# A change to a kernel

A Trainium2 kernel in raw Bass for eight cores. Each change is traced through the code before it is run; then its result is given, and at the end why.

## The inputs

From the reference program:

~~~python
kernel_name = 'mk_seq_preln_d1_jaxref_2048_0dc755'
~~~

The reference program's inputs, by name, type and shape, before any split over the cores:

~~~text
L0_attn_x: float32 [2, 4096, 2048]
L0_attn_wq: float32 [2048, 2048]
L0_attn_wk: float32 [2048, 512]
L0_attn_wv: float32 [2048, 512]
L0_attn_wo: float32 [2048, 2048]
L0_ffn_w_gate: float32 [8192, 2048]
L0_ffn_w_up: float32 [8192, 2048]
L0_ffn_w_down: float32 [2048, 8192]
~~~

## The kernel

This version passes the check below. Parts that the changes do not touch are left out, as marked.

~~~python
import numpy as np
from contextlib import ExitStack
import concourse.bass as bass
import concourse.mybir as mybir
from concourse.bass_utils import run_bass_kernel_spmd
from concourse.alu_op_type import AluOpType as OP
F32 = mybir.dt.float32
BF16 = mybir.dt.bfloat16
I32 = mybir.dt.int32
AF = mybir.ActivationFunctionType
AX = mybir.AxisListType.X
B, T, DM = 2, 4096, 2048
# ... lines 13 to 16 left out
KCH = DM // 128
# ... lines 18 to 21 left out
NTOK = 1024
NT = NTOK // 128
def build_nc():
    nc = bass.Bass("TRN2", target_bir_lowering=False)
    ctx = ExitStack()
    TE, VE, SE, SY, GP = nc.tensor, nc.vector, nc.scalar, nc.sync, nc.gpsimd
    def dram(name, shape, dt, kind):
        return nc.dram_tensor(name, shape, dt, kind=kind).ap()
    d_xq = dram("xq_rows", [NTOK, DM], F32, "ExternalInput")
    d_xkv = dram("x_kv", [T, DM], F32, "ExternalInput")
# ... lines 32 to 42 left out
    d_out = dram("out", [NTOK, DM], F32, "ExternalOutput")
    d_h = dram("h_spill", [FI // 128, 128, NTOK], F32, "Internal")
    d_rsp = dram("res_spill", [NTOK, DM], F32, "Internal")
# ... lines 46 to 49 left out
    def sem(name):
        return ctx.enter_context(nc.semaphore(name))
    def sb(stack, name, shape, dt):
        return stack.enter_context(nc.sbuf_tensor(name, shape, dt))
    def ps(stack, name, shape, dt):
        return stack.enter_context(nc.psum_tensor(name, shape, dt))
    def place(name, off, shape, dt):
        with ExitStack() as stack:
            if off:
                sb(stack, name + "_below", [128, off // 2], BF16)
            return sb(stack, name, shape, dt)
    K = 1024
    pbar = sem("pbar")
    bars = [0]
    def barrier():
        bars[0] += 5
        TE.drain().then_inc(pbar, 1)
        VE.drain().then_inc(pbar, 1)
        SE.drain().then_inc(pbar, 1)
        GP.drain().then_inc(pbar, 1)
        SY.drain().then_inc(pbar, 1)
        TE.wait_ge(pbar, bars[0])
        VE.wait_ge(pbar, bars[0])
        SE.wait_ge(pbar, bars[0])
        GP.wait_ge(pbar, bars[0])
        SY.wait_ge(pbar, bars[0])
    ident_s = sb(ctx, "ident_s", [128, 128], BF16)
    identf_s = sb(ctx, "identf_s", [128, 128], F32)
    eps_s = sb(ctx, "eps_s", [128, 1], F32)
    wacc = sb(ctx, "wacc", [128, 240], F32)
    wsml = sb(ctx, "wsml", [128, 16], F32)
# ... lines 81 to 88 stand in the diff
        SE.dma_start(out=buf[:, (a % 2) * 2048:(a % 2 + 1) * 2048],
                     in_=abs_src[a]).then_inc(abs_in[a % 2], 16)
    def abs_sum(a, buf, end):
        sl = buf[:, (a % 2) * 2048:(a % 2 + 1) * 2048]
        SE.wait_ge(abs_in[a % 2], 16 * (a // 2 + 1))
        SE.activation(sl, sl, AF.Abs, accum_out=wacc[:, a:a + 1]).then_inc(abs_done, 1)
# ... lines 95 to 101 stand in the diff
    first_group = [groups.index((ci, 0)) for ci in range(NCI)] + [NG]
    tiles_in = [[] for _ in range(NG)]
    loads_in = [[] for _ in range(NG)]
    blocks_in = [[] for _ in range(NG)]
    spread_after = {}
    for ci in range(1, NCI):
        f = first_group[ci - 1]
        at = 5 if ci == 1 else f
        spread_after[at] = ci
        for t in range(4):
            tiles_in[1 + t if ci == 1 else f - 4 + t].append(4 * ci + t)
            loads_in[at + (0, 0, 3, 4)[t]].append(4 * ci + t)
            blocks_in[at + (2, 3, 5, 6)[t]].append(4 * ci + t)
    tile_order = (7, 0, 6, 1, 5, 2, 4, 3)
    last_order = (3, 2, 1, 0, 4, 5, 6, 7)
    units = [(g, i) for g in range(KVH) for i in (tile_order if g < KVH - 1 else last_order)]
    steps = [(u, g, i, c) for u, (g, i) in enumerate(units) for c in range(i + 1)]
    NS = len(steps)
    first_step, last_step = {}, {}
    for s, (u, g, i, c) in enumerate(steps):
        first_step.setdefault(u, s)
        last_step[u] = s
    GSTEPS = NS // KVH
    LE, LT = 8, 10
    RING = 11
    passes = [(half, ob) for half in range(2) for ob in range(4)]
# ... lines 128 to 137 left out
    at_o = {n: m for m, (kind, n) in enumerate(staged) if kind == "o"}
    at_f = {n: m for m, (kind, n) in enumerate(staged) if kind == "f"}
    at_d = {n: m for m, (kind, n) in enumerate(staged) if kind == "d"}
# ... lines 141 to 146 left out
    def stages():
        stp = ExitStack()
        x_sb = place("x_sb", 0, [128, DM], F32)
# ... lines 150 to 152 left out
        x_first = place("x_first", 56 * K, [128, 4 * DM], F32)
# ... lines 154 to 193 left out
        def item_dst(i, x):
            kind, n = items[i]
            if kind == "q":
# ... lines 197 to 201 left out
        def tile_rows(j):
            return d_xq[j * 128:(j + 1) * 128, :] if j < 8 else d_xkv[(j - 8) * 128:(j - 7) * 128, :]
        def sync_p():
            def load_x(j):
                if j < 4:
                    SY.dma_start(out=x_first[:, j * DM:(j + 1) * DM],
                                 in_=tile_rows(j)).then_inc(xf_in[j], 16)
                    return
                for e in (2 * j, 2 * j + 1):
                    if e >= 10:
                        SY.wait_ge(x_free, e - 9)
                    SY.dma_start(out=x_sb[:, (e % 2) * 1024:(e % 2 + 1) * 1024],
                                 in_=tile_rows(j)[:, (e % 2) * 1024:(e % 2 + 1) * 1024]
                                 ).then_inc(x_in[e % 2], 16)
# ... lines 216 to 222 left out
            def load_w(i):
                kind, n = items[i]
                if i >= 3:
                    SY.wait_ge(w_lo, i - 2)
                src = d_wq[n % 16] if kind == "q" else (d_wk, d_wv)[n // 4][n % 4]
                SY.dma_start(out=item_src(i), in_=src).then_inc(w_in[i % 3], 16)
            def store(g):
                ci, gi = groups[g]
                SY.wait_ge(p_lo, g + 1)
                for x in range(2):
                    if ci < 2:
                        dst = d_q[x][gi, :, ci * 512:(ci + 1) * 512]
                    elif gi < 4:
# ... lines 236 to 242 left out
            load_x(0)
            load_x(1)
            SY.dma_start(out=identf_s[:, :], in_=d_identf).then_inc(s_cst, 16)
            SY.dma_start(out=ident_s[:, :], in_=d_ident).then_inc(s_cst, 16)
            load_x(2)
            load_x(3)
# ... lines 249 to 254 left out
            load_x(4)
            for g in range(NG):
# ... lines 257 to 262 left out
                if g + 1 < NG:
                    for j in tiles_in[g + 1]:
                        if j > 4:
                            load_x(j)
# ... lines 267 to 291 left out
        def tensor_p():
# ... lines 293 to 306 left out
            for g, (ci, gi) in enumerate(groups):
                if ci < 2:
                    TE.wait_ge(w_lo, item_of_q[g] + 1)
                elif g == 32:
# ... lines 311 to 348 left out
        def scalar_p():
# ... lines 350 to 364 left out
            def weight_hi(i):
                kind, n = items[i]
                SE.wait_ge(w_in[i % 3], 16 * (i // 3 + 1))
                if kind == "q" and n >= 2:
# ... lines 369 to 380 left out
            for g in range(NG):
# ... lines 382 to 387 left out
                if g == abs_first:
                    SE.wait_ge(w_lo, len(items))
                    abs_load(0, wf)
                    abs_load(1, wf)
                if abs_first < g < NG - 3 and abs_next < ABS_P:
                    abs_sum(abs_next, wf, ABS_P)
# ... lines 394 to 401 left out
                if abs_first < g < NG - 3 and g % 2 == 0 and abs_next < ABS_P:
                    abs_sum(abs_next, wf, ABS_P)
                    abs_next += 1
            assert abs_next == ABS_P
        def vector_p():
            def stats(j):
                c = 24 * (j % 2)
                for e in (2 * j, 2 * j + 1):
                    if j < 4:
                        VE.wait_ge(xf_in[j], 16)
                        x = x_first[:, j * DM:(j + 1) * DM]
# ... lines 413 to 478 left out
                ci = n // 4
                if n in (2, 3):
                    GP.wait_ge(tf_in[n - 2], 16)
                else:
                    GP.wait_ge(t_in[n % 2], 16 * (n // 2 if n >= 4 else 1))
                if n % 4 == 0 or n == 2:
                    GP.wait_ge(m_copied, ci + 1)
                x = by_token(block_src(n))
                GP.tensor_tensor(x, x, mean_b[:, :].unsqueeze(1).to_broadcast([128, 4, 512]),
                                 op=OP.subtract).then_inc(y_sub, 1)
        stp.close()
        st = ExitStack()
        kb = [[place(f"kb{x}{i}", o * K, [128, T], BF16) for i, o in enumerate(oo)]
              for x, oo in (("h", (0, 40)), ("l", (8, 48)))]
        qb = [place(f"qb{x}", o * K, [128, 3 * 512], BF16) for x, o in (("h", 16), ("l", 19))]
        mask_s = place("mask_s", 22 * K, [128, CH], BF16)
        cm = place("cm", 23 * K, [128, 16 * 4], F32)
        nb = place("nb", 23 * K + 256, [128, 2 * 4], F32)
        dn = place("dn", 23 * K + 288, [128, 2 * 32], F32)
        ds = place("ds", 23 * K + 544, [128, 4], F32)
        rd = place("rd", 23 * K + 576, [128, 2 * 4], F32)
        vb = [[place(f"vb{x}{i}", o * K, [128, T], BF16) for i, o in enumerate(oo)]
              for x, oo in (("h", (24, 168)), ("l", (32, 176)))]
        s_ring = place("s_ring", 56 * K, [128, RING * 2048], F32)
        of = place("of", 144 * K, [128, 512], F32)
        rbs = place("rbs", 146 * K, [128, 512], F32)
# ... lines 505 to 517 stand in the diff
        a_t, a_hi, a_lo, a_v = sem("a_t"), sem("a_hi"), sem("a_lo"), sem("a_v")
        s_rd, s_r, s_rb, s_of = sem("s_rd"), sem("s_r"), sem("s_rb"), sem("s_of")
# ... lines 520 to 527 stand in the diff
        def load_k(g):
            if g >= 2:
                SY.wait_ge(s_done, 4 * GSTEPS * (g - 1))
            for x in range(2):
                SY.dma_start(out=kb[x][g % 2][:, :], in_=d_k[x][g]).then_inc(k_in[g % 2], 16)
        def load_v(g, lo, hi):
            if g >= 2:
                SY.wait_ge(a_v, 4 * GSTEPS * (g - 1))
            for x in range(2):
                SY.dma_start(out=vb[x][g % 2][:, lo * 128:hi * 128].rearrange("p (k c) -> p k c", c=128),
                             in_=d_v[x][g][:, lo:hi, :]).then_inc(v_in[g % 2], 16)
        def load_q(u):
            g, i = units[u]
            if u >= 3:
                SY.wait_ge(s_done, 4 * (last_step[u - 3] + 1))
            for x in range(2):
                SY.dma_start(out=qb[x][:, (u % 3) * 512:(u % 3 + 1) * 512].rearrange(
                                 "p (h c) -> p h c", h=4),
                             in_=d_q[x][4 * g:4 * g + 4, :, i * 128:(i + 1) * 128].rearrange(
                                 "h p c -> p h c")).then_inc(q_in[u % 3], 16)
        def store_o(u):
            g, i = units[u]
            SY.wait_ge(s_ol, u + 1)
# ... lines 551 to 572 stand in the diff
                    if n == last_step[u] + LT + 3:
                        store_o(u)
                for g in range(2, KVH):
                    if n == GSTEPS * (g - 1) + LT + 2:
# ... lines 577 to 594 stand in the diff
                e = 4 * s + r
                if r == 0 and c == 0:
                    TE.wait_ge(q_in[u % 3], 32 * (u // 3 + 1))
                    if s % GSTEPS == 0:
                        TE.wait_ge(k_in[g % 2], 32 * (g // 2 + 1))
                if e >= 3:
                    TE.wait_ge(s_cp, e - 2)
                qc = slice((u % 3) * 512 + r * 128, (u % 3) * 512 + (r + 1) * 128)
                kc = slice(c * 512, (c + 1) * 512)
                kh, kl = kb[0][g % 2][:, kc], kb[1][g % 2][:, kc]
                out = sp[e % 3][:, :]
                if c == i:
                    TE.matmul(out, ident_s[:, :], mask_s[:, :], start=True, stop=False)
                TE.matmul(out, qb[0][:, qc], kh, start=(c < i), stop=False)
                TE.matmul(out, qb[0][:, qc], kl, start=False, stop=False)
                TE.matmul(out, qb[1][:, qc], kh, start=False, stop=True).then_inc(s_done, 1)
            def turn(s, r):
                e = 4 * s + r
                if e == 0:
                    TE.wait_ge(p_lo, NG)
                if r == 0:
                    TE.wait_ge(s_x, 4 * (s + 1))
                if e >= 2:
                    TE.wait_ge(a_lo, e - 1)
                for h in range(4):
                    o = (s % RING) * 2048 + h * 512 + r * 128
                    t = TE.transpose(tp[e % 2][:, h * 128:(h + 1) * 128], s_ring[:, o:o + 128],
                                     identf_s[:, :])
                t.then_inc(a_t, 1)
# ... lines 624 to 654 left out
            for n in range(END):
                for r in range(4):
                    if n < NS:
                        scores(n, r)
                    if 0 <= n - LT < NS:
                        turn(n - LT, r)
                    e = 4 * (n - LT) + r - 2
                    if 0 <= e < 4 * NS:
                        values(e)
                if NS + 2 <= n < NS + 10:
                    project(n - NS - 2)
        def vector_a():
            def take(s, r):
# ... lines 668 to 671 left out
                VE.wait_ge(s_done, e + 1)
                if s >= RING and r == 0:
                    VE.wait_ge(a_t, 4 * (s - RING + 1))
                if c > 0:
                    VE.wait_ge(s_cp, e - 3)
                prev = (cm[:, ((s - 1) % 16) * 4 + r:((s - 1) % 16) * 4 + r + 1] if c > 0 else NEG)
                VE.tensor_scalar(ring(s, r), sp[e % 3][:, :], 1.0, prev, op0=OP.mult,
                                 op1=OP.max, accum_out=acc).then_inc(s_cp, 1)
            def p_low(e):
                c = slice((e % 4) * 512, (e % 4 + 1) * 512)
                VE.wait_ge(a_hi, e + 1)
                VE.tensor_tensor(pt[1][:, c], tp[e % 2][:, :], pt[0][:, c],
                                 op=OP.subtract).then_inc(a_lo, 1)
            def denom(u):
                n = units[u][1] + 1
                VE.wait_ge(s_x, 4 * (last_step[u] + 1))
                o = (u % 2) * 32
                VE.reduce_sum(ds[:, :], dn[:, o:o + 4 * n].rearrange("p (c h) -> p h c", h=4),
                              axis=AX)
                VE.drain()
                if u >= 2:
                    VE.wait_ge(s_r, u - 1)
                VE.reciprocal(rd[:, (u % 2) * 4:(u % 2 + 1) * 4], ds[:, :]).then_inc(s_rd, 1)
            def scale_o(u):
                VE.wait_ge(s_rb, u + 1)
                if u >= 1:
# ... lines 698 to 708 stand in the diff
                        denom(u)
                for r in range(4):
                    if n < NS:
# ... lines 712 to 720 stand in the diff
                if n in (NS + 1, NS + 4, NS + 7):
                    second((n - NS) // 3)
        def scalar_a():
            def expo(s, r):
                u, g, i, c = steps[s]
                SE.wait_ge(s_nb, u + 1)
                k = (u % 2) * 32 + c * 4 + r
                SE.activation(ring(s, r), ring(s, r), AF.Exp,
                              bias=nb[:, (u % 2) * 4 + r:(u % 2) * 4 + r + 1], scale=SCALE,
                              accum_out=dn[:, k:k + 1]).then_inc(s_x, 1)
            def p_high(e):
                SE.wait_ge(a_t, e + 1)
                if e >= 4:
                    SE.wait_ge(a_v, e - 3)
                SE.copy(pt[0][:, (e % 4) * 512:(e % 4 + 1) * 512],
                        tp[e % 2][:, :]).then_inc(a_hi, 1)
            def r_copy(u):
                SE.wait_ge(s_r, u + 1)
                if u >= 1:
                    SE.wait_ge(s_of, u)
                SE.copy(rbs[:, :], rp[:, :]).then_inc(s_rb, 1)
            def o_high(u):
                SE.wait_ge(s_of, u + 1)
                if u >= 2:
                    SE.wait_ge(st_o[u % 2], 32 * (u // 2))
                SE.copy(ob[0][:, (u % 2) * 512:(u % 2 + 1) * 512], of[:, :]).then_inc(s_oh, 1)
            a = ABS_P
            SE.wait_ge(abs_done, ABS_P)
            abs_load(a, ab)
            abs_load(a + 1, ab)
            for n in range(END):
                for r in range(4):
                    if 0 <= n - LE < NS:
                        expo(n - LE, r)
                    if 0 <= n - LT < NS:
                        p_high(4 * (n - LT) + r)
                    for u in range(len(units)):
                        if r == 2 and n == last_step[u] + LT + 1:
                            r_copy(u)
                        if r == 0 and n == last_step[u] + LT + 2:
# ... lines 761 to 767 stand in the diff
        def gpsimd_a():
            for n in range(END):
                for u in range(len(units)):
                    if n == last_step[u]:
                        s = last_step[u]
                        GP.wait_ge(s_cp, 4 * (s + 1))
                        if u >= 2:
                            GP.wait_ge(s_x, 4 * (last_step[u - 2] + 1))
                        GP.tensor_scalar(nb[:, (u % 2) * 4:(u % 2 + 1) * 4],
                                         cm[:, (s % 16) * 4:(s % 16 + 1) * 4], -SCALE, None,
                                         op0=OP.mult).then_inc(s_nb, 1)
                    if n == last_step[u] + LT + 2:
                        GP.wait_ge(s_oh, u + 1)
                        c = slice((u % 2) * 512, (u % 2 + 1) * 512)
                        GP.tensor_tensor(ob[1][:, c], of[:, :], ob[0][:, c],
                                         op=OP.subtract).then_inc(s_ol, 1)
        st.close()
        stf = ExitStack()
        wf0, wf1, wf2 = [place(f"wf_{i}", o * K, [128, 2048], F32) for i, o in enumerate((152, 160, 192))]
        sg3 = place("sg3", 144 * K, [128, 2 * 2048], BF16)
        xqt0 = place("xqt0", 128 * K, [128, KCH * 512], BF16)
        xqr = place("xqr", 120 * K, [128, 2 * 2048], BF16)
        xsg = place("xsg", 16 * K, [128, NTOK], F32)
        fbn6 = place("f_bn6", 204 * K, [128, 8 * 24], F32)
        sm = place("f_sm", 204 * K + 768, [128, 160], F32)
        asum = place("asum", 204 * K + 1408, [128, 8], F32)
        onef = place("onef", 204 * K + 1440, [128, 128], F32)
        x1 = [place(f"x1_{i}", o * K, [128, 4 * DM], F32) for i, o in enumerate((56, 88))]
# ... lines 796 to 801 stand in the diff
        xqt1 = place("xqt1", 40 * K, [128, KCH * 512], BF16)
        wf34 = place("wf34", 168 * K, [128, 2 * 2048], F32)
        h_abs = place("h_abs", 88 * K, [128, 2 * 512], F32)
        ad = place("ad", 92 * K, [128, 2 * 2048], F32)
        tg = place("tg", 184 * K, [128, 3 * 512], F32)
        hb = [place(f"hb{i}", o * K, [128, 512], F32) for i, o in enumerate((190, 200, 202))]
        hmx = place("hmx", 20 * K, [128, NTOK], F32)
        hf = place("hf", 0, [128, 4 * NTOK], F32)
        hfi = place("hfi", 0, [128, 4 * NTOK], I32)
        ro = place("ro", 0, [128, 8 * 512], F32)
        hx = place("hx", 128 * K, [128, 4 * NTOK], F32)
        hxi = place("hxi", 128 * K, [128, 4 * NTOK], I32)
        rrb = place("rrb", 88 * K, [128, NTOK], F32)
        wd = place("wd", 92 * K, [128, 6 * 2048], BF16)
        hq = [place(f"hq{o}", o * K, [128, n * NTOK], BF16)
              for o, n in ((56, 16), (116, 2), (24, 8), (40, 8), (168, 8), (184, 4), (200, 2), (20, 2),
                           (128, 8), (120, 4), (16, 2))]
        hq_at = [(t, k * NTOK) for t, n in zip(hq, (16, 2, 8, 8, 8, 4, 2, 2, 8, 4, 2)) for k in range(n)]
        wq_t, xqt = [wq0, wq1], [xqt0, xqt1]
        alias = ExitStack()
        tr = [ps(alias, f"ftr{i}", [128, 1024], BF16) for i in range(2)]
        alias.close()
        alias = ExitStack()
        ps(alias, "scp_below", [128, 512], F32)
        scp = ps(alias, "scp", [128, 4], F32)
        alias.close()
# ... lines 828 to 831 left out
        s_cols, s_tot, s_wsc = sem("scale_cols"), sem("scale_tot"), sem("scale_ready")
        ot_in = [sem("ot_in0"), sem("ot_in1")]
        r_in = [sem("r_in0"), sem("r_in1")]
# ... lines 835 to 858 left out
            return wf34[:, (s - 3) * 2048:(s - 2) * 2048]
        def o_rows(x, i):
            if i < 4:
                return osb0[x][:, i * 2048:(i + 1) * 2048]
            return osb1[x][i - 4][:, :]
        def g_bank(u):
            return bank[(2, 4, 0)[u % 3]][:, :]
        def u_bank(u):
            return bank[(3, 5, 1)[u % 3]][:, :]
        def x1_block(i, ob):
            c = (i % 4) * DM + ob * 512
            return x1[i // 4][:, c:c + 512]
        def load(m):
            kind, n = staged[m]
            if before_in_slot[m] is not None:
                SY.wait_ge(it_done, before_in_slot[m] + 1)
            if 48 <= m < 50:
                SY.wait_ge(o_mm, 128)
            if kind == "o":
                src = d_wo[n % 16]
            elif kind == "d":
                src = d_wd[n]
            else:
                src = (d_wg, d_wu)[n // 4 % 2][n // 8 * 4 + n % 4]
            SY.dma_start(out=slot_ap(m), in_=src).then_inc(it_in[slot_of[m]], 16)
        def load_o(i):
# ... lines 885 to 894 stand in the diff
                    i = half * 4 + t
                    SY.wait_ge(s_x1, 4 * p + t + 1)
                    SY.dma_start(out=d_rsp[i * 128:(i + 1) * 128, ob * 512:(ob + 1) * 512],
                                 in_=x1_block(i, ob)).then_inc(st_r[half], 16)
            def store_h(u):
                oc, half, it = units_f[u]
# ... lines 901 to 919 stand in the diff
            store_x1(7)
            load(48)
            load(49)
            for u in range(NU):
                if u >= 1:
                    store_h(u - 1)
                if u >= 8 and 42 + u < at_d[6]:
                    load(42 + u)
            store_h(NU - 1)
        def project(part):
            n, t = divmod(part, 4)
            p, g = divmod(n, 4)
            half, ob = passes[p]
            if t == 0:
                if n % 16 == 0:
                    TE.wait_ge(ot_in[half], 128)
                TE.wait_ge(it_done, at_o[n] + 1)
            if n == 0 and t == 0:
                TE.wait_ge(s_cp, 4 * NS)
            if n == 0 and t == 3:
                TE.wait_ge(s_of, len(units) - 1)
            if n == 4 and t == 0:
                TE.wait_ge(s_of, len(units))
                TE.wait_ge(s_rb, len(units))
            if g == 0 and 4 * p + t >= 6:
                TE.wait_ge(s_x1, 4 * p + t - 5)
# ... lines 946 to 955 left out
        def tensor_f():
# ... lines 957 to 968 left out
            def spread(half):
                TE.wait_ge(s_xg, half + 1)
                TE.wait_ge(s_ev, 8 * half + 7)
                for t in range(4):
                    x = TE.transpose(trf[0][:, t * 128:(t + 1) * 128],
                                     s_gate[:, 4 * half + t:4 * half + t + 1].to_broadcast([128, 128]),
                                     identf_s[:, :])
                x.then_inc(s_xt, 1)
            def gate_up(u):
                oc, half, it = units_f[u]
                if u in (0, 4):
                    TE.wait_ge(s_ev, 8 * (half + 1))
                if u < 3:
                    TE.wait_ge(s_x1, (28, 30, 32)[u])
                xt = xqt[half]
                for wi, out in ((0, g_bank(u)), (1, u_bank(u))):
                    if half == 0 and it == 0:
                        TE.wait_ge(it_done, at_f[8 * oc + 4 * wi + 3] + 1)
                    if u >= 3:
                        TE.wait_ge((s_tg, s_h)[wi], u - 2)
                    w = wq_t[oc % 2][wi]
                    for k in range(KCH):
                        t = TE.matmul(out, w[:, k * 512 + it * 128:k * 512 + (it + 1) * 128],
                                      xt[:, k * 512:(k + 1) * 512], start=(k == 0),
                                      stop=(k == KCH - 1))
                    t.then_inc((s_g, s_u)[wi], 1)
# ... lines 995 to 1001 stand in the diff
                if 20 <= n < 24:
                    turn(n - 20)
                if n == 23:
                    spread(0)
            for u in range(NU):
                gate_up(u)
                if u == 2:
                    turn(4)
                    turn(5)
                if u == 3:
                    turn(6)
                    turn(7)
                    spread(1)
                if u == 112:
                    TE.wait_ge(s_cols, 2)
                    TE.matmul(scp[:, :], onef[:, :], asum[:, 4:8], start=True,
                              stop=True).then_inc(s_tot, 1)
            TE.wait_ge(s_hm, NU)
            TE.wait_ge(s_xb, 2)
            for t in range(8):
                x = TE.transpose(trf[t // 4][:, (t % 4) * 128:(t % 4 + 1) * 128],
                                 hmx[:, t * 128:(t + 1) * 128], identf_s[:, :])
            x.then_inc(s_ht, 1)
        def first(m):
            kind, n = staged[m]
            SE.wait_ge(it_in[slot_of[m]], 16 * fills[m])
            if kind == "o":
                if n == 0:
                    SE.wait_ge(s_done, 4 * NS)
# ... lines 1031 to 1034 left out
            else:
                e = n if kind == "f" else 128 + n
# ... lines 1037 to 1044 left out
                half = wsml[:, 4 + n // 4 % 2:5 + n // 4 % 2] if kind == "f" else wsml[:, 6:7]
                SE.activation(sg3[:, (e % 2) * 2048:(e % 2 + 1) * 2048], slot_ap(m), AF.Sign,
                              bias=half, scale=1.0).then_inc(it_act, 1)
        def scalar_f():
            def root(half):
                SE.wait_ge(s_var, half + 1)
                SE.activation(s_std8[:, 4 * half:4 * half + 4], mean8[:, 4 * half:4 * half + 4, 1],
                              AF.Sqrt, bias=eps_s[:, 0:1], scale=1.0).then_inc(s_std, 1)
            def evict(i):
                if i == 4:
                    SE.wait_ge(o_mm, 128)
                for a in range(2):
                    SE.wait_ge(s_t, 2 * i + a + 1)
                    dst = xqt[i // 4][:, a * 4096:(a + 1) * 4096].rearrange("p (k c) -> p k c", k=8)
                    SE.copy(dst[:, :, (i % 4) * 128:(i % 4 + 1) * 128],
                            tr[a][:, :].rearrange("p (k c) -> p k c", k=8)).then_inc(s_ev, 1)
            def spread(half):
                SE.wait_ge(s_xt, half + 1)
                SE.copy(xsg[:, half * 512:(half + 1) * 512], trf[0][:, :]).then_inc(s_xb, 1)
            def silu(u):
                SE.wait_ge(s_tg, u + 1)
                c = slice((u % 3) * 512, (u % 3 + 1) * 512)
                SE.activation(tg[:, c], tg[:, c], AF.Silu).then_inc(s_sg, 1)
            def absolute(u):
                SE.wait_ge(s_h, u + 1)
                if u >= 2:
                    SE.wait_ge(s_hm, u - 1)
                SE.activation(h_abs[:, (u % 2) * 512:(u % 2 + 1) * 512],
                              hb[u % 3][:, :], AF.Abs).then_inc(s_ab, 1)
# ... lines 1074 to 1079 stand in the diff
                    evict(n - 5)
                if kind == "f" and n == 8:
                    spread(0)
            root(1)
            for u in range(NU):
                silu(u)
                if u == 1:
                    evict(4)
                    evict(5)
                if u == 2:
                    evict(6)
                    evict(7)
                    spread(1)
                if u >= 7 and 41 + u < at_d[6]:
                    first(41 + u)
# ... lines 1095 to 1105 stand in the diff
                        load_h(ic)
                if u == 127:
                    SE.wait_ge(s_u, 124)
                    for ic in range(4, 8):
                        load_h(ic)
        def second(m):
            kind, n = staged[m]
            VE.wait_ge(it_act, m + 1)
            if kind == "o":
                c = slice((n % 2) * 2048, (n % 2 + 1) * 2048)
                VE.tensor_tensor(wo[1][:, c], slot_ap(m), wo[0][:, c],
                                 op=OP.subtract).then_inc(it_done, 1)
            elif kind == "d":
                if n >= 6:
                    VE.wait_ge(s_mm, 8 * (n - 5))
                VE.scalar_tensor_tensor(wd[:, (n % 6) * 2048:(n % 6 + 1) * 2048], slot_ap(m),
                                        wsml[:, 6:7], sg3[:, (n % 2) * 2048:(n % 2 + 1) * 2048],
                                        op0=OP.is_gt, op1=OP.min).then_inc(it_done, 1)
            else:
                oc, wi, kq = n // 8, n // 4 % 2, n % 4
                if n == 0:
                    VE.wait_ge(o_mm, 64)
                if n == 8:
                    VE.wait_ge(st_r[0], 256)
                if oc >= 2 and n % 8 == 0:
                    VE.wait_ge(s_u, 8 * (oc - 1))
                VE.scalar_tensor_tensor(wq_t[oc % 2][wi][:, kq * 2048:(kq + 1) * 2048],
                                        slot_ap(m), wsml[:, 4 + wi:5 + wi],
                                        sg3[:, (n % 2) * 2048:(n % 2 + 1) * 2048],
                                        op0=OP.is_gt, op1=OP.min).then_inc(it_done, 1)
        def scale_cols(k):
# ... lines 1137 to 1149 stand in the diff
            half = (slice(4, 6), slice(6, 7))[k]
            VE.wait_ge(s_tot, k + 1)
            VE.tensor_scalar(wsml[:, c], scp[:, c], float(2.0 ** -24), EPS, op0=OP.mult, op1=OP.add)
            VE.drain()
            VE.tensor_scalar(wsml[:, half], wsml[:, c], 0.5, None, op0=OP.mult).then_inc(s_wsc, 1)
            VE.drain()
        def vector_f():
            def add(p):
                half, ob = passes[p]
                if ob == 0:
                    VE.wait_ge(r_in[half], 64)
                for t in range(4):
                    i = half * 4 + t
                    VE.wait_ge(o_mm, 16 * p + 12 + t + 1)
                    VE.tensor_tensor(x1_block(i, ob), bank[(4 * p + t) % 6][:, :], x1_block(i, ob),
                                     op=OP.add).then_inc(s_x1, 1)
                for t in range(4):
                    i = half * 4 + t
                    VE.wait_ge(s_x1, 4 * p + t + 1)
                    VE.bn_stats(fbn6[:, 24 * i + 6 * ob:24 * i + 6 * (ob + 1)], x1_block(i, ob))
                    VE.tensor_reduce(mx[:, 4 * i + ob:4 * i + ob + 1], x1_block(i, ob), axis=AX,
                                     op=OP.max)
                    VE.tensor_reduce(mn[:, 4 * i + ob:4 * i + ob + 1], x1_block(i, ob), axis=AX,
                                     op=OP.min)
            def scales(half):
                h4 = slice(4 * half, 4 * half + 4)
# ... lines 1176 to 1181 left out
                VE.tensor_reduce(s_amax[:, h4], mx[:, h16].rearrange("p (t c) -> p t c", c=4),
                                 axis=AX, op=OP.max)
                VE.tensor_reduce(s_amin[:, h4], mn[:, h16].rearrange("p (t c) -> p t c", c=4),
                                 axis=AX, op=OP.min)
# ... lines 1186 to 1205 left out
            def quantise(i):
                x = x1[i // 4][:, (i % 4) * DM:(i % 4 + 1) * DM]
# ... lines 1208 to 1213 left out
                    VE.wait_ge(s_t, 2 * (i - 1))
                VE.tensor_scalar(xqr[:, (i % 2) * 2048:(i % 2 + 1) * 2048], x, MAGIC, MAGIC,
                                 op0=OP.add, op1=OP.subtract).then_inc(s_row, 1)
            def gate(u):
                half = units_f[u][1]
                VE.wait_ge(s_g, u + 1)
                if u in (0, 4):
                    VE.wait_ge(s_xb, half + 1)
                VE.tensor_tensor(tg[:, (u % 3) * 512:(u % 3 + 1) * 512], g_bank(u),
                                 xsg[:, half * 512:(half + 1) * 512],
                                 op=OP.mult).then_inc(s_tg, 1)
            def hidden(u):
                c = slice((u % 3) * 512, (u % 3 + 1) * 512)
                VE.wait_ge(s_u, u + 1)
                VE.wait_ge(s_sg, u + 1)
                if u >= 3:
                    VE.wait_ge(st_h[u % 3], 16 * (u // 3))
                    VE.wait_ge(s_ab, u - 2)
                VE.tensor_tensor(hb[u % 3][:, :], u_bank(u), tg[:, c], op=OP.mult).then_inc(s_h, 1)
            def largest(u):
                half = units_f[u][1]
                hm = hmx[:, half * 512:(half + 1) * 512]
                VE.wait_ge(s_ab, u + 1)
                if u == 0:
                    VE.wait_ge(s_z, 1)
                else:
# ... lines 1240 to 1253 stand in the diff
                    quantise(0)
                    quantise(1)
                if kind == "f" and n in (5, 6):
                    quantise(n - 3)
            add(7)
            scales(1)
            quantise(4)
            quantise(5)
            for u in range(NU):
                gate(u)
                if u < 2:
                    quantise(6 + u)
                if u >= 8 and 40 + u < at_d[6]:
                    second(40 + u)
                hidden(u)
                if u >= 1:
                    largest(u - 1)
                if u == 111:
                    scale_cols(1)
                if u == 114:
                    scale_read(1)
            largest(NU - 1)
            VE.wait_ge(s_ht, 1)
            for a in range(2):
                VE.tensor_reduce(hm8[:, 4 * a:4 * a + 4],
                                 trf[a][:, :].rearrange("p (t c) -> p t c", c=128), axis=AX,
# ... lines 1280 to 1315 left out
        def sync_down():
# ... lines 1317 to 1331 left out
            for d in range(6, ND):
# ... lines 1333 to 1335 left out
                load(at_d[d])
# ... lines 1337 to 1368 left out
        def scalar_down():
# ... lines 1370 to 1372 left out
            for n in range(ND - 5):
                if n >= 1:
                    first(at_d[n + 5])
                if n < 16:
                    for ic in range(4 * n, 4 * n + 4):
# ... lines 1378 to 1381 left out
                        elif 48 <= ic < 60:
# ... lines 1383 to 1432 left out
def make_in_maps(L0_attn_x, L0_attn_wq, L0_attn_wk, L0_attn_wv, L0_attn_wo,
# ... lines 1434 to 1441 left out
    wq = blocks(L0_attn_wq, DM, 128)
# ... lines 1443 to 1464 left out
def assemble_out(results):
    out = np.empty((B, T, DM), dtype=np.float32)
# ... lines 1467 to 1475 left out
~~~

## The check

Each version is built for the chip and then run in the instruction-level simulator with its race detector on. The run must end, and the outputs must be finite and agree with the reference within bounds. A version can fail by a data race, a semaphore race, a deadlock, NaN or inf, wrong values, a read of memory that it has not written, or a refusal by the build. The simulator fills memory that was never written with NaN and refuses most reads of bytes that still belong to an earlier tile. The race detector takes semaphore waits and drains, with what follows from them, as order. Queue order serves between TensorE's matmuls and transposes, except in the row-tile case below; on another engine it does not order a compute instruction's write after an earlier compute instruction's read, whatever the distance. It also counts as data races, when nothing orders them, two engines on one PSUM bank and 32-partition quadrant, reads included; two matmuls from different row tiles of one tiling mode into one bank and quadrant; and two Pool instructions in which different Q7 cores both read or both write the same 16 partitions, the cores being counted from each operand's start partition. A wait on an engine's compute instruction covers its earlier compute instructions. Most reads of SBUF or PSUM bytes last written under another tensor's name are refused, padding included.

## Change 1, to the kernel above

~~~diff
--- before.py
+++ after.py
@@ -81,8 +81,7 @@
     fin = sb(ctx, "fin", [128, 16], F32)
     s_cst, s_eps = sem("cst"), sem("eps")
     abs_src = [d[i] for d in (d_wg, d_wu, d_wd) for i in range(64)]
-    ABS_N = 176
-    ABS_V = 2 * (len(abs_src) - ABS_N)
+    ABS_N = len(abs_src)
     abs_in = [sem("abs_in0"), sem("abs_in1")]
     abs_done = sem("abs_done")
     def abs_load(a, buf):
@@ -95,7 +94,7 @@
         if a + 2 < end:
             SE.wait_ge(abs_done, a + 1)
             abs_load(a + 2, buf)
-    ABS_P, ABS_A = 89, 128
+    ABS_P, ABS_A, ABS_O = 89, 120, 128
     NCI = 10
     groups = [(ci, gi) for ci in range(NCI) for gi in range(16 if ci < 2 else 8)]
     NG = len(groups)
@@ -505,13 +504,10 @@
         ob = [place(f"ob{x}", o * K, [128, 2 * 512], BF16) for x, o in (("h", 148), ("l", 150))]
         ab = place("ab2", 152 * K, [128, 2 * 2048], F32)
         pt = [place(f"pt{x}", o * K, [128, 4 * 512], BF16) for x, o in (("h", 184), ("l", 188))]
-        av = place("av", 192 * K, [128, 3 * 1024], F32)
         tp = [ps(st, f"tp{i}", [128, 512], F32) for i in range(2)]
         op = [ps(st, f"op{i}", [128, 512], F32) for i in range(2)]
         sp = [ps(st, f"sp{i}", [128, 512], F32) for i in range(3)]
         rp = ps(st, "rp", [128, 512], F32)
-        av_in = [sem(f"av_in{i}") for i in range(3)]
-        av_done = sem("av_done")
         k_in, v_in = [sem("k_in0"), sem("k_in1")], [sem("v_in0"), sem("v_in1")]
         q_in = [sem(f"q_in{i}") for i in range(3)]
         s_done, s_cp, s_nb, s_x = sem("s_done"), sem("s_cp"), sem("s_nb"), sem("s_x")
@@ -520,8 +516,7 @@
         s_oh, s_ol = sem("s_oh"), sem("s_ol")
         st_o = [sem("st_o0"), sem("st_o1")]
         END = NS + LT + 3
-        def half_tile(h):
-            return av[:, (h % 3) * 1024:(h % 3 + 1) * 1024]
+        last_in_ring = [max(range(i, NS, RING)) for i in range(RING)]
         def ring(s, r):
             o = (s % RING) * 2048 + r * 512
             return s_ring[:, o:o + 512]
@@ -551,22 +546,10 @@
             for x in range(2):
                 SY.dma_start(out=d_o[x][i, g], in_=ob[x][:, (u % 2) * 512:(u % 2 + 1) * 512]
                              ).then_inc(st_o[u % 2], 16)
-        def load_half(h):
-            if h >= 3:
-                SY.wait_ge(av_done, h - 2)
-            SY.dma_start(out=half_tile(h),
-                         in_=abs_src[ABS_N + h // 2][:, (h % 2) * 1024:(h % 2 + 1) * 1024]
-                         ).then_inc(av_in[h % 3], 16)
         def sync_a():
             for g in range(2):
                 load_v(g, 28, 32)
-            for h in range(3):
-                load_half(h)
-            next_half = 3
             for n in range(END + 1):
-                if n >= 13 and n % 2 == 1 and next_half < ABS_V:
-                    load_half(next_half)
-                    next_half += 1
                 for u in range(len(units)):
                     if u >= 3 and n == last_step[u - 3] + 1:
                         load_q(u)
@@ -577,18 +560,22 @@
                         load_k(g)
                         load_v(g, 0, 32)
                 if n == NS - 14:
+                    load(2)
+                if n == NS - 11:
                     SY.wait_ge(abs_done, ABS_A)
                     load(0)
                     load(1)
-                    SY.wait_ge(av_done, ABS_V)
-                    load(2)
-                if n == NS - 11:
                     SY.wait_ge(a_v, 4 * GSTEPS * (KVH - 1))
                     SY.wait_ge(st_o[0], 32 * 14)
                     SY.wait_ge(st_o[1], 32 * 14)
                     for i in range(4):
                         load_o(i)
-            assert next_half == ABS_V
+                for i in range(1, 8):
+                    if n == last_in_ring[i] + LT + 1:
+                        SY.wait_ge(a_t, 4 * (last_in_ring[i] + 1))
+                        load_x(i)
+                if n in (NS + 2, NS + 5, NS + 8):
+                    load(3 + (n - NS - 2) // 3)
         def tensor_a():
             def scores(s, r):
                 u, g, i, c = steps[s]
@@ -698,11 +685,6 @@
                     VE.wait_ge(s_ol, u)
                 VE.tensor_tensor(of[:, :], op[u % 2][:, :], rbs[:, :],
                                  op=OP.mult).then_inc(s_of, 1)
-            def sum_half(h):
-                VE.wait_ge(av_in[h % 3], 16 * (h // 3 + 1))
-                VE.reduce_sum(wacc[:, ABS_N + h:ABS_N + h + 1], half_tile(h), axis=AX,
-                              apply_absolute_value=True).then_inc(av_done, 1)
-            h = 0
             for n in range(END):
                 for u in range(len(units)):
                     if n == last_step[u] + LE + 1:
@@ -712,9 +694,6 @@
                         take(n, r)
                     if 0 <= n - LT < NS:
                         p_low(4 * (n - LT) + r)
-                    if r == 1 and n >= 12 and n % 2 == 0 and h < ABS_V:
-                        sum_half(h)
-                        h += 1
                 for u in range(len(units)):
                     if n == last_step[u] + LT + 1:
                         scale_o(u)
@@ -761,7 +740,7 @@
                             o_high(u)
                 if n in (NS, NS + 3, NS + 6):
                     first((n - NS) // 3)
-                if n >= 12 and n % 3 == 0 and a < ABS_A:
+                if n >= 12 and n % 4 == 0 and a < ABS_A:
                     abs_sum(a, ab, ABS_A)
                     a += 1
             assert a == ABS_A
@@ -796,6 +775,7 @@
         osb0 = [place(f"osb{x}0", o * K, [128, 4 * 2048], BF16) for x, o in (("h", 0), ("l", 24))]
         osb1 = [[place(f"osb{x}1{t}", o * K, [128, 2048], BF16) for t, o in enumerate(oo)]
                 for x, oo in (("h", (168, 172, 176, 180)), ("l", (184, 188, 200, 20)))]
+        ao = place("ao", 128 * K, [128, 2 * 2048], F32)
         wo = [place(f"wo{x}", o * K, [128, 2 * 2048], BF16) for x, o in (("h", 40), ("l", 48))]
         wq0 = [place(f"w{x}q0", o * K, [128, KCH * 512], BF16) for x, o in (("g", 0), ("u", 24))]
         wq1 = [place(f"w{x}q1", o * K, [128, KCH * 512], BF16) for x, o in (("g", 56), ("u", 72))]
@@ -885,10 +865,10 @@
             for x in range(2):
                 SY.dma_start(out=o_rows(x, i).rearrange("p (g c) -> p g c", g=KVH),
                              in_=d_o[x][i].rearrange("g p c -> p g c")).then_inc(ot_in[i // 4], 16)
+        def load_x(i):
+            SY.dma_start(out=x1[i // 4][:, (i % 4) * DM:(i % 4 + 1) * DM],
+                         in_=d_xq[i * 128:(i + 1) * 128, :]).then_inc(r_in[i // 4], 16)
         def sync_f():
-            def load_x(i):
-                SY.dma_start(out=x1[i // 4][:, (i % 4) * DM:(i % 4 + 1) * DM],
-                             in_=d_xq[i * 128:(i + 1) * 128, :]).then_inc(r_in[i // 4], 16)
             def store_x1(p):
                 half, ob = passes[p]
                 for t in range(4):
@@ -901,19 +881,15 @@
                 SY.wait_ge(s_h, u + 1)
                 SY.dma_start(out=d_h[oc * 4 + it, :, half * 512:(half + 1) * 512],
                              in_=hb[u % 3][:, :]).then_inc(st_h[u % 3], 16)
-            for m in range(3, 48):
+            SY.wait_ge(a_t, 4 * NS)
+            load_x(0)
+            for m in range(6, 48):
                 load(m)
-                if m == 3:
-                    SY.wait_ge(a_t, 4 * NS)
                 if m == 7:
                     SY.wait_ge(st_o[0], 32 * 16)
                     SY.wait_ge(st_o[1], 32 * 16)
-                if m < 7:
-                    load_x(m - 3)
-                elif m < 11:
+                if 7 <= m < 11:
                     load_o(m - 3)
-                elif m < 15:
-                    load_x(m - 7)
                 for p in range(1, 8):
                     if m == at_o[4 * p + 1] + 4:
                         store_x1(p - 1)
@@ -995,7 +971,7 @@
             for n in range(2, 32):
                 for t in range(4):
                     project(4 * n + t)
-                if n == 3:
+                if n == 13:
                     TE.wait_ge(s_cols, 1)
                     TE.matmul(scp[:, :], onef[:, :], asum[:, 0:4], start=True,
                               stop=True).then_inc(s_tot, 1)
@@ -1074,6 +1050,12 @@
             for m in range(3, 48):
                 first(m)
                 kind, n = staged[m]
+                if m == 4:
+                    SE.wait_ge(a_t, 4 * NS)
+                    abs_load(ABS_A, ao)
+                    abs_load(ABS_A + 1, ao)
+                if kind == "o" and 6 <= n < 6 + ABS_O - ABS_A:
+                    abs_sum(ABS_A + n - 6, ao, ABS_O)
                 if kind == "f" and n == 2:
                     root(0)
                 if kind == "f" and 5 <= n < 9:
@@ -1095,11 +1077,11 @@
                 absolute(u)
                 if u == 8:
                     SE.wait_ge(s_row, 8)
-                    SE.wait_ge(abs_done, ABS_A)
-                    abs_load(ABS_A, ad)
-                    abs_load(ABS_A + 1, ad)
-                if 10 <= u < 106 and u % 2 == 0:
-                    abs_sum(ABS_A + (u - 10) // 2, ad, ABS_N)
+                    SE.wait_ge(abs_done, ABS_O)
+                    abs_load(ABS_O, ad)
+                    abs_load(ABS_O + 1, ad)
+                if 10 <= u < 106 and (u - 10) % 3 < 2:
+                    abs_sum(ABS_O + (u - 10) // 3 * 2 + (u - 10) % 3, ad, ABS_N)
                 if u == 124:
                     SE.wait_ge(s_u, 120)
                     for ic in range(4):
@@ -1137,13 +1119,13 @@
             if k == 0:
                 VE.memset(onef[:, :], 1.0)
                 VE.memset(asum[:, :], 0.0)
-                VE.wait_ge(abs_done, ABS_A)
+                VE.wait_ge(abs_done, ABS_O)
                 VE.drain()
                 for wi in range(2):
                     VE.reduce_sum(asum[:, wi:wi + 1], wacc[:, wi * 64:(wi + 1) * 64], axis=AX)
             else:
                 VE.wait_ge(abs_done, ABS_N)
-                VE.reduce_sum(asum[:, 6:7], wacc[:, 128:ABS_N + ABS_V], axis=AX)
+                VE.reduce_sum(asum[:, 6:7], wacc[:, 128:ABS_N], axis=AX)
             VE.drain().then_inc(s_cols, 1)
         def scale_read(k):
             c = (slice(0, 2), slice(2, 3))[k]
@@ -1240,14 +1222,15 @@
                     VE.wait_ge(s_hm, u)
                 VE.tensor_tensor(hm, hm, h_abs[:, (u % 2) * 512:(u % 2 + 1) * 512],
                                  op=OP.max).then_inc(s_hm, 1)
-            scale_cols(0)
             for m in range(3, 48):
                 second(m)
                 kind, n = staged[m]
-                if kind == "o" and n == 8:
-                    scale_read(0)
                 if kind == "o" and n % 4 == 1 and n >= 4:
                     add(n // 4 - 1)
+                if kind == "o" and n == 13:
+                    scale_cols(0)
+                if kind == "o" and n == 15:
+                    scale_read(0)
                 if kind == "o" and n == 18:
                     scales(0)
                 if kind == "f" and n == 2:
~~~

### Trace

1. Hunks in order.
- `ABS_N` becomes 192, and `ABS_V` goes. `ABS_P, ABS_A, ABS_O = 89, 120, 128`.
- `av`, `av_in`, `av_done`, `half_tile`, `load_half` and `sum_half` go. `last_in_ring` is added.
- `sync_a`: `load(2)` at n = NS-14 loses its `av_done` wait. The `abs_done` wait, `load(0)` and `load(1)` move to NS-11. `load_x(1..7)` follow ring slots, and `load(3..5)` run at NS+2, +5, +8.
- `scalar_a`: abs pace is every fourth n, up to 120.
- `ao` is placed at 128K, 16K long. `load_x` moves to the outer level.
- `sync_f` waits `a_t`, does `load_x(0)`, then loads from m = 6.
- `tensor_f`: the first `scp` matmul moves to n == 13.
- `scalar_f`: `ao` sums at o 6..13, `ad` sums at two of three u.
- `scale_cols` uses `ABS_O` and `wacc[:, 128:192]`. `vector_f` calls it at o 13 and `scale_read(0)` at o 15.

2. Counts in phase a. Tiles i = 0..7 give 36 steps per group, and four groups give NS = 144, END = 157. Sums run at n = 12, 16, ..., and 31 of them (89..119) end at n = 132. `assert a == ABS_A` holds. `SY.wait_ge(abs_done, ABS_A)` sits at n = 133, and SE at n <= 132 needs nothing that SY issues from 133 on: the last `load_q(31)` is at n = 123. The first store after 133 is u = 28 at n = 135. `o_high(30)` needs it only at n = 147.

3. Does `load(2)` at n = 130 land on live bytes? Slot 2 is `wf2`, 192K..200K. Phase a now has nothing there: `pt` ends at 192K and `vb` at 184K. As for the previous stage's bytes, the removed `load_half(0)` wrote 192K early in the same SY stream with no wait of its own, after the same prior SY instructions. Whatever ordered that write against the earlier stage also precedes this one. The handover lines are left out.

4. `load(0)` and `load(1)` write 152K and 160K, the two halves of `ab`. The last `ab` sum is a = 119, covered by `abs_done >= 120`. `abs_sum(118)` and `abs_sum(119)` start no further load, since a + 2 < 120 is false.

5. Ring slots against `x1`. Slot i is at 56K + 8K*i, and tile i of `x1` is at the same place (`x1[1]` starts at 88K, slot 4). `last_in_ring` is 143 for slot 0 and 133..139 for slots 1..7. `load_x(1)` is at n = 144 and waits `a_t` 536, which `turn(133, 3)` gives at TE n = 143. `load_x(7)` is at n = 150 and waits 560. Are exp and the VE writes covered too? `turn` waits `s_x, 4 * (s + 1)`, exp follows `s_nb`, and that follows `s_cp`. No later step reuses these slots. Tile 0 waits for `a_t` 576 in `sync_f`. `r_in[0]` and `r_in[1]` each still get four increments of 16, matching 64.

6. Can SY block at the new loads? `load(3)` at n = 146 presumably reuses slot 0, as the slot assignment is left out. It would then wait for `it_done` 1, from `second(0)` at VE n = 145, after `first(0)` at SE n = 144, which needs `s_done` 576 from TE n = 143. `load(4)` at 149 follows `second(1)` at 148, and `load(5)` at 152 follows `second(2)` at 151. In the middle, `store_o(30)` at n = 148 is needed by no compute engine in phase a, since `o_high(31)` waits `st_o[1]` 480, met by u = 29 stored at n = 141. `project(0)` needs `ot_in[0]`, filled by `load_o(0..3)` at n = 133. `project(3)` needs `s_of` 31, which `scale_o(30)` gives at n = 146. No cycle appears.

7. Phase f on SY: `load(6)`, `load(7)`, then the `st_o` waits, then `load_o(4..7)` at m = 7..10. All reach full `st_o` 512 before writing `osb1`, over `vb`, `pt` and 20K..24K. Its 200K..204K part no longer has `av` under it.

8. `ao` covers 128K..144K, ring slots 9 and 10. `SE.wait_ge(a_t, 4 * NS)` precedes both loads, so their last transposes are done. Sums take a = 120..127 for n = 6..13. a = 120 waits `abs_in[0]` 16*61, and loads 0, 2, ..., 120 are 61. Refills wait `abs_done, a + 1`. The later owner is `xqt0`, written by `evict(0)`, also on SE. Queue order alone does not protect a write after a read there. The chain is VE waiting `abs_done` 128 in `scale_cols(0)`, then `quantise` raising `s_row`, TE's turn raising `s_t`, and `evict` waiting `s_t`. The turn's own wait is on left-out lines, but it reads `xqr`.

9. Could the late scale hang? VE: `second(o13)`, `add(2)` (needs `o_mm` 48, projects up to n = 11), then `abs_done` 128. SE gives 128 right after `first(o13)`. TE finishes project 52..55, waits `s_cols` 1 and raises `s_tot`. VE does `second(o14)`, `second(o15)` and `scale_read(0)`. TE's project at n = 12 wants `s_x1` up to 10, which `add(2)` gives, and that precedes `scale_cols`. f 0 cannot precede o 15: its `second` waits `o_mm` 64, which needs o 15 done. So `wsml[:, 4:6]` is written before VE uses it. SE's wait in `first` is left out, but `s_wsc` exists for it.

10. PSUM: `scp` is in the second bank, shared with `tp[1]` and `tr[1]`. At n = 13, `s_cols` follows VE's `p_low` by its drain, and SE's `p_high` by `abs_done`. The next tenant is turn(0) at n = 20, behind the quantise that follows `scale_read(0)`. Projection banks appear to be the six others: the waits on `s_cp`, `s_of` and `s_rb` fit that, though the list is left out.

11. The `ad` sums: u = 10, 11, 13, 14, ..., 103, 104 give 128, 129, ..., 190, 191, so 64 sums and no gap. The load follows `s_row` 8 and `abs_done` 128. `scale_cols(1)` at u = 111 waits 192 and reads 64 written columns. `wd` overwrites 92K only when d items reach VE, after that wait: d 0 would be about m = 160, u = 120. The factor 2^-24 matches 64 tiles of 128 x 2048.

12. Moving the memsets past `add(0..2)`: `asum` starts at 204K+1408, exactly where `sm` (768 + 640) ends, and `onef` starts at 1440. No statistic is erased. `VE.drain()` stands between memset and sum, and before `s_cols`.

13. Weighing: no fault was found. The riskiest new access is `load_x(i)` into the ring while attention still runs, closed by `SY.wait_ge(a_t, 4 * (last_in_ring[i] + 1))`. Next is `ao` under `xqt0`, closed by `VE.wait_ge(abs_done, ABS_O)` before the quantise chain. The residue is in left-out lines. The forecast is a pass.

Verdict before the run: it passes the check (chance of passing: 86 in 100).

### Result

The version passed the check. It also gave the right result on a Trainium2 chip.

## Why change 1 passed

A near version deadlocked:

~~~text
DeadlockException: Deadlock detected!
simulate(): machine quiescent with 5 timeline(s) still parked — deadlock:
  Core 0: SP is stuck at I-7669 (EventSemaphore, just before kernel.py:868): a_t (Sem148) is 576 and must be >= 580. Everything found on this core that adds to it has run; PE I-15768 (Matmult, kernel.py:607) is the last in program order.
  Core 0: PL is stuck at I-32408 (EventSemaphore, just before kernel.py:1274): o_mm (Sem174) is 18 and must be >= 128. PE I-23086 (Matmult, kernel.py:929) would add 1, but comes 12 instructions after I-23074, where PE is stuck; 109 more instructions would add to it.
[cut]
~~~

From that version to this one:

~~~diff
--- before.py
+++ after.py
@@ -517,4 +517,5 @@
         st_o = [sem("st_o0"), sem("st_o1")]
         END = NS + LT + 3
+        last_in_ring = [max(range(i, NS, RING)) for i in range(RING)]
         def ring(s, r):
             o = (s % RING) * 2048 + r * 512
@@ -571,6 +572,6 @@
                         load_o(i)
                 for i in range(1, 8):
-                    if n == RING * (NS // RING) + i + LT + 1:
-                        SY.wait_ge(a_t, 4 * (RING * (NS // RING) + i + 1))
+                    if n == last_in_ring[i] + LT + 1:
+                        SY.wait_ge(a_t, 4 * (last_in_ring[i] + 1))
                         load_x(i)
                 if n in (NS + 2, NS + 5, NS + 8):
~~~

The likeliest break is the early reload of the score ring with `x1` tiles while attention still runs: each load must wait for the last step that used its slot. With NS = 144 and RING = 11, `last_in_ring` is 143 for slot 0 and 133 to 139 for slots 1 to 7. So `SY.wait_ge(a_t, 4 * (last_in_ring[i] + 1))` asks for 536 to 560. `turn` raises `a_t` once per (s, r), 576 in all, and waits for `s_x` before it reads, so the softmax writes are covered too.

The near version took `RING * (NS // RING) + i`, which is 143 + i. For i = 1 that names step 144, which does not exist. Its branch still fires, at n = 155 inside `range(END + 1)` with END = 157, and asks for 580. The message shows exactly this: SP stuck, `a_t` 576, needed 580, every increment already run. SP then issues nothing more, and the other engines park behind it. The rule comes from the code and the message: a wait must not exceed the increments that exist.

`ao` has its own guard, `SE.wait_ge(a_t, 4 * NS)`. The later `xqt0` write over it rests on `VE.wait_ge(abs_done, ABS_O)` and then the `s_row`, `s_t` chain, partly on left-out lines.

The trace in hindsight. Step 5 decided it: it ran `last_in_ring` to 133..139 and the waits to 536 and 560, both recounted correct and below the 576 increments. It names the turn that supplies 536, so it closes reachability as well as order. Step 3 rests on left-out handover lines, step 6 on the left-out slot assignment ("presumably"), step 8 on the unseen wait in the turn, step 9 on the wait in `first`, step 10 on the bank list. The pass settles these doubts for the simulator, and the separate chip run gave the right result.

To carry over. When a load is moved early into ring slots and waits on a per-step counter, compute the last step that really exists for each slot, and compare every wait value with the counter's total increments, above all when the step count is not a multiple of the ring size.
